# Tail of the mixture-of-experts layer: how the last block's residual rows reach the SBUF tile that the final sum uses

A Trainium2 kernel in Tile, reviewed for correctness before it was run.

## The reference

~~~python
import numpy as np
import jax
import jax.numpy as jnp
def _softmax(x, axis=-1):
    return jax.nn.softmax(x, axis=axis)
def _gelu(x):
    return jax.nn.gelu(x, approximate=True)
def _silu(x):
    return jax.nn.silu(x)
def _sigmoid(x):
    return jax.nn.sigmoid(x)
def _layernorm(x, axis=-1, eps=1e-05):
    m = jnp.mean(x, axis=axis, keepdims=True)
    v = jnp.var(x, axis=axis, keepdims=True)
    return (x - m) / jnp.sqrt(v + eps)
def _scatter_add(tgt, idx, src, axis=0):
    return tgt.at[idx].add(src)
def _segment_sum(src, seg, n):
    return jax.ops.segment_sum(src, seg, n)
kernel_name = 'mk_adaln_ffn_d2_seqx_r4_6b55d6'
def setup_inputs(seed: int=0):
    np.random.seed(seed)
    _w = jnp.asarray
    def _rec_inputs():
        import jax
        import jax.numpy as jnp
        _rk = jax.random.key(seed)
        x = -0.000125 + 0.9999 * jax.random.normal(jax.random.fold_in(_rk, 1), (16, 256, 512), jnp.float32)
        _lenS = 256 - jax.random.randint(jax.random.fold_in(_rk, 7), (16,), 0, max(1, 256 // 4) + 1, jnp.int32)
        _lenS2 = 256 - jax.random.randint(jax.random.fold_in(_rk, 8), (16,), 0, max(1, 256 // 4) + 1, jnp.int32)
        cond_2048 = 7.82532e-05 + 0.0100527 * jax.random.normal(jax.random.fold_in(_rk, 11), (16, 512), jnp.float32)
        return (x, cond_2048)
    x, cond_2048 = _rec_inputs()
    def _L0_cond_setup():
        import jax, jax.numpy as jnp
        import numpy as np
        NUM_BLOCKS = 8
        NUM_LAYERS = 4
        EPS = 1e-06
        key = jax.random.key(seed)
        ks = jax.random.split(key, 6)
        B, S, H = (4, 1024, 512)
        inputs = jax.random.normal(ks[0], (B, S, H), dtype=jnp.float32)
        query_vectors = jax.random.normal(ks[1], (NUM_LAYERS, H), dtype=jnp.float32) * 0.01
        lim = float(np.sqrt(6.0 / (H + H)))
        Wk = jax.random.uniform(ks[2], (H, H), minval=-lim, maxval=lim, dtype=jnp.float32)
        Wo = jax.random.uniform(ks[3], (H, H), minval=-lim, maxval=lim, dtype=jnp.float32)
        rms_weight = jnp.ones((H,), dtype=jnp.float32)
        ln_gamma = jnp.ones((H,), dtype=jnp.float32)
        ln_beta = jnp.zeros((H,), dtype=jnp.float32)
        return {'inputs': inputs, 'layer_idx': 1, 'rms_weight': rms_weight, 'query_vectors': query_vectors, 'Wk': Wk, 'Wo': Wo, 'ln_gamma': ln_gamma, 'ln_beta': ln_beta}
    _L0_cond_all = _L0_cond_setup()
    _L0_cond_in = {k: v for k, v in _L0_cond_all.items() if k in ('rms_weight', 'Wk', 'Wo', 'ln_gamma', 'ln_beta')}
    del _L0_cond_all
    def _L0_ffn_setup():
        import jax, jax.numpy as jnp
        import numpy as np
        N_EMBD = 512
        D_FF = 4 * N_EMBD
        BATCH, SEQ = (4, 512)
        EPS = 1e-05
        def rmsnorm(x):
            return x * jax.lax.rsqrt(jnp.mean(x * x, axis=-1, keepdims=True) + 1e-06)
        def activation_quant(x):
            scale = 127.0 / jnp.clip(jnp.max(jnp.abs(x), axis=-1, keepdims=True), EPS, None)
            return jnp.clip(jnp.round(x * scale), -128, 127) / scale
        def weight_quant(w):
            scale = 1.0 / jnp.clip(jnp.mean(jnp.abs(w)), EPS, None)
            return jnp.clip(jnp.round(w * scale), -1, 1) / scale
        def bitlinear(x, w):
            xn = rmsnorm(x)
            xq = xn + jax.lax.stop_gradient(activation_quant(xn) - xn)
            wq = w + jax.lax.stop_gradient(weight_quant(w) - w)
            return jnp.einsum('bsi,oi->bso', xq, wq)
        key = jax.random.key(seed)
        k0, k1, k2, k3 = jax.random.split(key, 4)
        x = jax.random.normal(k0, (BATCH, SEQ, N_EMBD), dtype=jnp.float32)
        s_in = 1.0 / np.sqrt(N_EMBD)
        s_ff = 1.0 / np.sqrt(D_FF)
        w1 = jax.random.normal(k1, (D_FF, N_EMBD), dtype=jnp.float32) * s_in
        w2 = jax.random.normal(k2, (D_FF, N_EMBD), dtype=jnp.float32) * s_in
        w3 = jax.random.normal(k3, (N_EMBD, D_FF), dtype=jnp.float32) * s_ff
        return {'x': x, 'w1': w1, 'w2': w2, 'w3': w3}
    _L0_ffn_all = _L0_ffn_setup()
    _L0_ffn_in = {k: v for k, v in _L0_ffn_all.items() if k in ('w1', 'w2', 'w3')}
    del _L0_ffn_all
    def _L1_cond_setup():
        import jax, jax.numpy as jnp
        import numpy as np
        key = jax.random.key(seed)
        k1, k2 = jax.random.split(key)
        B, T, C, K = (4, 1024, 512, 4)
        x = jax.random.normal(k1, (B, T, C), dtype=jnp.float32)
        w = jax.random.normal(k2, (K, 1, C), dtype=jnp.float32) * 0.1
        return {'x': x, 'w': w}
    _L1_cond_all = _L1_cond_setup()
    _L1_cond_in = {k: v for k, v in _L1_cond_all.items() if k in ()}
    del _L1_cond_all
    def _L1_ffn_setup():
        import jax, jax.numpy as jnp
        import numpy as np
        K_TOP = 2
        key = jax.random.key(seed)
        k0, k1, k2 = jax.random.split(key, 3)
        B, S, D, E, F = (4, 512, 512, 8, 512)
        x = jax.random.normal(k0, (B, S, D), dtype=jnp.float32)
        Wr = jax.random.normal(k1, (D, E), dtype=jnp.float32) * 0.02
        We = jax.random.normal(k2, (E, D, F), dtype=jnp.float32) * 0.02
        be = jnp.zeros((E, F), dtype=jnp.float32)
        return {'x': x, 'Wr': Wr, 'We': We, 'be': be}
    _L1_ffn_all = _L1_ffn_setup()
    _L1_ffn_in = {k: v for k, v in _L1_ffn_all.items() if k in ('Wr', 'We', 'be')}
    del _L1_ffn_all
    return {'x': x, 'cond_2048': cond_2048, 'L0_cond_rms_weight': _L0_cond_in['rms_weight'], 'L0_cond_Wk': _L0_cond_in['Wk'], 'L0_cond_Wo': _L0_cond_in['Wo'], 'L0_cond_ln_gamma': _L0_cond_in['ln_gamma'], 'L0_cond_ln_beta': _L0_cond_in['ln_beta'], 'L0_ffn_w1': _L0_ffn_in['w1'], 'L0_ffn_w2': _L0_ffn_in['w2'], 'L0_ffn_w3': _L0_ffn_in['w3'], 'L1_ffn_Wr': _L1_ffn_in['Wr'], 'L1_ffn_We': _L1_ffn_in['We'], 'L1_ffn_be': _L1_ffn_in['be']}
def reference(x, cond_2048, L0_cond_rms_weight, L0_cond_Wk, L0_cond_Wo, L0_cond_ln_gamma, L0_cond_ln_beta, L0_ffn_w1, L0_ffn_w2, L0_ffn_w3, L1_ffn_Wr, L1_ffn_We, L1_ffn_be):
    import jax
    import jax.numpy as jnp
    def _L0_cond_ref(inputs, layer_idx, rms_weight, query_vectors, Wk, Wo, ln_gamma, ln_beta):
        import jax, jax.numpy as jnp
        import numpy as np
        NUM_BLOCKS = 8
        NUM_LAYERS = 4
        EPS = 1e-06
        B, S, H = inputs.shape
        block_size = max(1, S // NUM_BLOCKS)
        n_blocks = S // block_size
        block_repr = inputs.reshape(B, n_blocks, block_size, H).sum(axis=2)
        keys = jnp.einsum('bnh,kh->bnk', block_repr, Wk)
        rms = jnp.sqrt(jnp.mean(keys * keys, axis=-1, keepdims=True) + EPS)
        keys = keys / rms * rms_weight
        q = query_vectors[layer_idx]
        scores = jnp.einsum('bnh,h->bn', keys, q)
        attn = jax.nn.softmax(scores, axis=-1)
        attended = jnp.einsum('bn,bnh->bh', attn, block_repr)
        attended = jnp.broadcast_to(attended[:, None, :], (B, S, H))
        proj = jnp.einsum('bsh,kh->bsk', attended, Wo)
        x = inputs + proj
        mu = jnp.mean(x, axis=-1, keepdims=True)
        var = jnp.mean((x - mu) ** 2, axis=-1, keepdims=True)
        out = (x - mu) / jnp.sqrt(var + EPS) * ln_gamma + ln_beta
        return out
    def _L0_ffn_ref(x, w1, w2, w3):
        import jax, jax.numpy as jnp
        import numpy as np
        N_EMBD = 512
        D_FF = 4 * N_EMBD
        BATCH, SEQ = (4, 512)
        EPS = 1e-05
        def rmsnorm(x):
            return x * jax.lax.rsqrt(jnp.mean(x * x, axis=-1, keepdims=True) + 1e-06)
        def activation_quant(x):
            scale = 127.0 / jnp.clip(jnp.max(jnp.abs(x), axis=-1, keepdims=True), EPS, None)
            return jnp.clip(jnp.round(x * scale), -128, 127) / scale
        def weight_quant(w):
            scale = 1.0 / jnp.clip(jnp.mean(jnp.abs(w)), EPS, None)
            return jnp.clip(jnp.round(w * scale), -1, 1) / scale
        def bitlinear(x, w):
            xn = rmsnorm(x)
            xq = xn + jax.lax.stop_gradient(activation_quant(xn) - xn)
            wq = w + jax.lax.stop_gradient(weight_quant(w) - w)
            return jnp.einsum('bsi,oi->bso', xq, wq)
        h = jax.nn.silu(bitlinear(x, w1)) * bitlinear(x, w2)
        return bitlinear(h, w3)
    def _L1_cond_ref(x, w):
        import jax, jax.numpy as jnp
        import numpy as np
        K = w.shape[0]
        C = x.shape[-1]
        y = jax.lax.conv_general_dilated(x, w, window_strides=(1,), padding=[(K - 1, 0)], dimension_numbers=('NHC', 'HIO', 'NHC'), feature_group_count=C)
        return y
    def _L1_ffn_ref(x, Wr, We, be):
        import jax, jax.numpy as jnp
        import numpy as np
        K_TOP = 2
        logits = jnp.einsum('bsd,de->bse', x, Wr)
        w, sel = jax.lax.top_k(logits, K_TOP)
        w = jax.nn.softmax(w, axis=-1)
        E = We.shape[0]
        gate = jnp.einsum('bsk,bske->bse', w, jax.nn.one_hot(sel, E, dtype=w.dtype))
        out = jnp.zeros(x.shape[:2] + (We.shape[2],), dtype=x.dtype)
        for e in range(E):
            out = out + gate[..., e:e + 1] * (jnp.einsum('bsd,df->bsf', x, We[e]) + be[e])
        return out
    x = x + _L0_ffn_ref(_L0_cond_ref(x, 1, L0_cond_rms_weight, cond_2048, L0_cond_Wk, L0_cond_Wo, L0_cond_ln_gamma, L0_cond_ln_beta), L0_ffn_w1, L0_ffn_w2, L0_ffn_w3)
    x = x + _L1_ffn_ref(_L1_cond_ref(x, cond_2048[:, None, :]), L1_ffn_Wr, L1_ffn_We, L1_ffn_be)
    return x
_drawn_inputs = setup_inputs
def setup_inputs(seed=0):
    import zlib
    import numpy as np
    out = dict(_drawn_inputs(seed))
    spreads = {'L0_cond_rms_weight': (1.0, 0.2),
     'L0_cond_ln_gamma': (1.0, 0.2),
     'L0_cond_ln_beta': (0.0, 0.1),
     'L1_ffn_be': (0.0, 0.1)}
    factors = {'L1_ffn_We': 4.453}
    for name, (base, spread) in spreads.items():
        noise = np.random.default_rng([zlib.crc32(name.encode()), seed]).standard_normal(out[name].shape)
        drawn = base * np.exp(spread * noise) if base else spread * noise
        out[name] = jnp.asarray(drawn.astype(out[name].dtype))
    for name, factor in factors.items():
        out[name] = (out[name] * factor).astype(out[name].dtype)
    return out
~~~

## The kernel before

This version passed the check below.

Parts that the change does not touch are left out, as marked.

~~~python
from contextlib import ExitStack
import numpy as np
import concourse.bass as bass
import concourse.tile as tile
from concourse import mybir
from concourse._compat import with_exitstack
from concourse.bass_types import dram_disjoint_views
F32 = mybir.dt.float32
BF16 = mybir.dt.bfloat16
I32 = mybir.dt.int32
U32 = mybir.dt.uint32
F8 = mybir.dt.float8e4
ET = mybir.EngineType
AF = mybir.ActivationFunctionType
ALU = mybir.AluOpType
AX = mybir.AxisListType
P = 128
MAGIC = 12582912.0
BIG = 3.0e38
TOP = 2
PH = 8
NBLK = 8
FAR = 1.0e6
SPARE = PH
@with_exitstack
def adaln_ffn_kernel(ctx: ExitStack, tc: tile.TileContext, t: dict, out: bass.AP):
    nc = tc.nc
    x = t["x"]
    NB, _, _, C = x.shape
    B, NT = t["batch_of"].shape[1], NB * P * PH
    S = NT // B
    KC = C // P
    FF = t["w1T"].shape[1]
    KF = FF // P
    NF = FF // 512
    NE = t["We"].shape[0]
    RB = B // NB
    UR = P // RB
    UA = S // NBLK // PH
    AB = P // UA
    GC = P // PH
    NG = C // GC
    TAPS = t["cond"].shape[0]
    LAGS = TAPS // PH + 1
# ... lines 45 to 47 left out
    ROW = C + 4
    UPDATES = range(1, NB + 1)
    NS = TOP * NT // P + NE - 1
    S_KEEP = TOP * PH * (NB - 1) - (NE - 1)
    S_PURE = TOP * PH * (NB - 1) + NE - 1
    RS = NT + P
    const = ctx.enter_context(tc.tile_pool(name="const", bufs=1))
    small = ctx.enter_context(tc.tile_pool(name="small", bufs=2))
    xp = ctx.enter_context(tc.tile_pool(name="xp", bufs=2))
    first_c = tc.alloc_tile_pool(name="first_c", bufs=1, side="right")
    work = tc.alloc_tile_pool(name="work", bufs=2, side="right")
    dram = ctx.enter_context(tc.tile_pool(name="dram", bufs=1, space=bass.MemoryType.DRAM))
    ps_mm = ctx.enter_context(tc.tile_pool(name="ps_mm", bufs=4, space=bass.MemoryType.PSUM))
    ps_o = ctx.enter_context(tc.tile_pool(name="ps_o", bufs=1, space=bass.MemoryType.PSUM))
    ps_t = ctx.enter_context(tc.tile_pool(name="ps_t", bufs=2, space=bass.MemoryType.PSUM))
    ps_c = ctx.enter_context(tc.tile_pool(name="ps_c", bufs=1, space=bass.MemoryType.PSUM))
    def psum(pool, shape, dtype=F32):
        return pool.tile(shape, dtype, name="acc_ps", tag="ps")
    sync = mybir.DependencyInfo(mybir.DependencyClass.Sync, mybir.DependencyReason.DATA)
    in_turn = mybir.DependencyInfo(mybir.DependencyClass.NoSync, mybir.DependencyReason.DATA)
    def given(pool, name, shape, engine):
        it = pool.tile(shape, F32, name=name)
# ... lines 70 to 72 left out
    ident16 = const.tile([P, P], BF16, name="ident16")
    nc.vector.tensor_copy(ident16, ident)
    ones = const.tile([P, P], F32, name="ones")
    nc.vector.memset(ones, 1.0)
    neg_half = const.tile([P, 2], F32, name="neg_half")
    nc.vector.memset(neg_half, -0.5)
    neg_magic = const.tile([P, 1], F32, name="neg_magic")
    nc.vector.memset(neg_magic, -MAGIC)
    w1q = first_c.tile([P, KC, FF], F8, name="w1q")
    w2q = first_c.tile([P, KC, FF], F8, name="w2q")
    w3q = first_c.tile([P, KF, C], F8, name="w3q")
    wm = [const.tile([P, 1], F32, name=f"wm{i}") for i in range(3)]
    gamma = first_c.tile([P, C], F32, name="gamma")
    beta = first_c.tile([P, C], F32, name="beta")
    def inv_sqrt(y, a):
        return nc.gpsimd.tensor_tensor(y, a, neg_half[: a.shape[0], : a.shape[1]], ALU.pow)
    proj_d = dram.tile([B, C], F32, name="proj_d")
    routed = nc.dram_tensor("routed", (NE * RS + P, ROW), F32, kind="Internal").ap()
# ... lines 91 to 96 left out
    x1_d = dram.tile([P, PH, C], F32, name="x1_d")
    kept = nc.dram_tensor("kept", (NT + (NS - S_KEEP) * P, C), F32, kind="Internal").ap()
    from_kept, *keep_v = dram_disjoint_views(kept[:, :], 1 + NS - S_KEEP)
    keep_v = iter(keep_v)
    X = [None] * NB
    def load_x(n, engine):
        X[n] = xp.tile([P, PH, C], F32, tag="x", name="xt")
        for p in range(0, PH, 2):
            engine.dma_start(out=X[n][:, p : p + 2, :], in_=x_v[n][:, p : p + 2, :])
    cond = tc.alloc_tile_pool(name="cond", bufs=1)
    load_x(0, nc.sync)
    wk = cond.tile([P, KC, C], F32, name="wk")
    nc.sync.dma_start(out=wk, in_=t["WkT"].rearrange("(k p) f -> p k f", p=P))
    blk = given(cond, "blk", [P, t["blk"].shape[1]], nc.scalar)
    key_w, query = [cond.tile([AB * (NB - 1), C], F32, name=name) for name in ("key_w", "query")]
# ... lines 112 to 114 left out
    wo = cond.tile([P, KC, C], F32, name="wo")
    big = tc.alloc_tile_pool(name="big", bufs=8)
    EIGHTH = [P, KC, 512]
    def order_behind(late, *early):
        for it in early:
            tc.add_manual_dep(late.ins, it.ins.name, in_turn, reason="an engine's order")
    class Weight:
        def __init__(self, i, name, wq, by_rows):
            self.i, self.wq, self.by_rows = i, wq, by_rows
            self.width = wq.shape[1] * wq.shape[2]
            self.st = [big.tile(EIGHTH, F32, tag="big", name="st") for _ in range(4)]
            self.part = small.tile([P, 4], F32, tag="part", bufs=3, name="part")
# ... lines 127 to 133 left out
        def abs_sum(self, c, engine):
# ... lines 135 to 137 left out
            junk = work.tile([P, 4, 512], BF16, tag="hq", name="junk")
            return nc.scalar.activation(junk, chunk, AF.Abs, accum_out=part)
        def scale_from_sums(self, *behind):
# ... lines 141 to 143 left out
            tot = small.tile([P, 1], F32, tag="s1", bufs=3)
            nc.vector.tensor_reduce(tot, tot_ps, AX.X, ALU.add)
            nc.vector.tensor_scalar(wm[self.i], tot, 1.0 / (P * self.width), 1e-5, ALU.mult, ALU.max)
            self.scale = const.tile([P, 1], F32, name=f"wscale{self.i}")
# ... lines 148 to 165 left out
    def phase_sum(xs):
        it = cond.tile([P, C], F32, name="phase_sum")
# ... lines 168 to 170 left out
    def attention(n0, n1, xs):
        R = (n1 - n0) * AB
# ... lines 173 to 175 left out
        brT = cond.tile([P, KC, R], F32, tag="brT")
        br = cond.tile([R, C], F32, tag="br")
# ... lines 178 to 202 left out
        sq = cond.tile([R, C], F32, tag="sq")
        kss = cond.tile([R, 1], F32, tag="kss")
        marks["kss", n0] = nc.scalar.activation(sq, k_ps, AF.Square, accum_out=kss)
        kw = cond.tile([R, C], F32, tag="kw")
        nc.vector.tensor_tensor(kw, k_ps, key_w[:R], ALU.mult)
        krms = cond.tile([R, 1], F32, tag="krms")
        marks["krms", n0] = nc.vector.tensor_scalar(krms, kss, 1.0 / C, 1e-6, ALU.mult, ALU.add)
        inv_sqrt(krms, krms)
        score = cond.tile([R, 1], F32, tag="score")
# ... lines 212 to 222 left out
        row = cond.tile(rows, F32, tag="row")
        scores = row_ps.rearrange("o (b n) -> o b n", n=NBLK)
        rmax = cond.tile([1, nb, 1], F32, tag="rmax")
        nc.vector.tensor_reduce(rmax, scores, AX.X, ALU.max)
        nc.vector.tensor_tensor(row, scores, rmax.broadcast_to(rows), ALU.subtract)
        rexp = cond.tile(rows, F32, tag="rexp")
        marks["exp", n0] = nc.scalar.activation(rexp, row, AF.Exp)
        rsum = cond.tile([1, nb, 1], F32, tag="rsum")
        nc.vector.tensor_reduce(rsum, rexp, AX.X, ALU.add)
        nc.vector.reciprocal(rsum, rsum)
        attn = cond.tile(rows, F32, tag="attn")
# ... lines 234 to 239 left out
        col = small.tile([R, 1], F32, tag="s1", bufs=3)
        nc.vector.tensor_copy(col, col_ps)
        amat = cond.tile([R, nb], F32, tag="amat")
# ... lines 243 to 248 left out
        if n0 == 0:
            each = [P, KC, UR, nb]
            att = cond.tile(each, F32, tag="att_each")
            nc.vector.tensor_copy(att, att_ps.unsqueeze(2).broadcast_to(each))
            att = att.rearrange("p k u b -> p k (u b)")
        else:
            att = cond.tile([P, KC, nb], F32, tag="att")
# ... lines 256 to 263 left out
        if n0 == 0:
            pbs[0] = work.tile([P, C], F32, tag="pb", bufs=1, name="pb")
            pb_ps.append(proj_ps)
        else:
            proj = cond.tile([nb, C], F32, tag="proj")
# ... lines 269 to 271 left out
    def quant_scale(ss, mx, width, n):
        ms = small.tile([P, n], F32, tag=f"ms{n}")
        nc.gpsimd.tensor_scalar(ms, ss, 1.0 / width, 1e-6, ALU.mult, ALU.add)
        r = small.tile([P, n], F32, tag=f"r{n}")
        inv_sqrt(r, ms)
        am = small.tile([P, n], F32, tag=f"am{n}")
        nc.vector.tensor_tensor(am, mx, r, ALU.mult)
        dq = small.tile([P, n], F32, tag=f"dq{n}")
        nc.vector.tensor_scalar(dq, am, 1e-5, 1.0 / 127.0, ALU.max, ALU.mult)
        iq = small.tile([P, n], F32, tag=f"iq{n}")
        nc.vector.reciprocal(iq, dq)
        sc = small.tile([P, n], F32, tag=f"sc{n}")
# ... lines 284 to 288 left out
    def layernorm(i):
        n, p0 = divmod(2 * i, PH)
        if p0 == 0 and n > 0:
            pbs[n] = work.tile([P, C], F32, tag="pb", bufs=1, name="pb")
# ... lines 293 to 297 left out
        y = work.tile([P, 2, C], F32, tag="y", bufs=1)
        st = small.tile([P, 2, 6], F32, tag="bn")
        mv = small.tile([P, 2, 2], F32, tag="mv")
# ... lines 301 to 307 left out
        ve = small.tile([P, 2], F32, tag="ve")
        nc.gpsimd.tensor_scalar(ve, mv[:, :, 1], 1e-6, 1.0, ALU.add, ALU.mult)
        rstd = small.tile([P, 2], F32, tag="rstd")
        inv_sqrt(rstd, ve)
        q = work.tile([P, 2, C], BF16, tag="q", bufs=1)
        ss = small.tile([P, 2], F32, tag="ss")
# ... lines 314 to 318 left out
        mx = small.tile([P, 2], F32, tag="mx")
# ... lines 320 to 326 left out
    def turn_q(i):
# ... lines 328 to 332 left out
        qTs[i] = work.tile([P, KC, 2 * P], BF16, tag="qT", name="qT")
        nc.scalar.copy(qTs[i], qT_ps)
        for w in range(2):
            c = small.tile([P, 2], F32, tag=f"c{w}", name="c")
            nc.vector.tensor_scalar(c, dq, wm[w], None, ALU.mult)
            norm[i].append(c)
    def glu(m, f):
        i, j = divmod(m, 2)
        if f == 0:
            hs[m] = work.tile([P, FF], F32, tag="h", name="h")
# ... lines 343 to 354 left out
    def quant_h(m):
        h = hs.pop(m)
        hq = hqs[m] = work.tile([P, FF], BF16, tag="hq", name="hq")
        hss = small.tile([P, 1], F32, tag="hss")
        nc.scalar.activation(hq, h, AF.Square, accum_out=hss)
        hmx = small.tile([P, 1], F32, tag="hmx")
# ... lines 361 to 365 left out
    def turn_h(m):
        hq = hqs.pop(m)
        hdq = c3s[m]
        c3s[m] = small.tile([P, 1], F32, tag="c3", bufs=3, name="c3")
# ... lines 370 to 372 left out
        for hf in range(2):
# ... lines 374 to 376 left out
            hqT = work.tile([P, half, P], BF16, tag="hqT", name="hqT")
            nc.scalar.copy(hqT, hT_ps)
            hqTs[m].append(hqT)
    def down(m):
# ... lines 381 to 391 left out
        if p % 2:
            pair = slice(p - 1, p + 1)
            if n == NB - 1:
                nc.sync.dma_start(out=x1_d[:, pair, :], in_=X[n][:, pair, :])
            else:
                stored.append(nc.sync.dma_start(out=out_x1_v[n][:, pair, :], in_=X[n][:, pair, :]))
    out_x1_v = out_x1[0:NT, :].rearrange("(n u p) c -> n u p c", u=P, p=PH)
    NM = NB * PH
    STEPS, AHEAD = 6 * PH, 6 + 2
# ... lines 401 to 454 left out
    for n in range(2, NB):
        xs = []
        for p in range(0, PH, KC):
            half = big.tile(EIGHTH, F32, tag="big", name="later")
# ... lines 459 to 492 left out
    last = ctx.enter_context(tc.tile_pool(name="last", bufs=1))
    we = last.tile([P, NE, KC, C], F32, name="we")
    for e in range(NE):
        nc.gpsimd.dma_start(out=we[:, e], in_=t["We"][e].rearrange("(k p) f -> p k f", p=P))
    wr = last.tile([P, KC, NE], F32, name="wr")
# ... lines 498 to 504 left out
    table = last.tile([P, 3], F32, name="table")
    def empty_rows(pool):
        it = pool.tile([P, ROW], F32, tag="y", bufs=1, name="empty")
# ... lines 508 to 514 left out
    conv_p = ctx.enter_context(tc.tile_pool(name="conv_p", bufs=2))
    moe = ctx.enter_context(tc.tile_pool(name="moe", bufs=2))
    tabp = ctx.enter_context(tc.tile_pool(name="tabp", bufs=1))
    G4 = 4
    HALO = (LAGS - 1) * RB
    haloed = [conv_p.tile([P, G4, HALO + P], F32, name=f"xT{i}", bufs=1) for i in range(2)]
    for xT in haloed:
        nc.gpsimd.memset(xT[:, :, 0:HALO], 0.0)
    def conv(n, banks, pool, ahead):
# ... lines 524 to 535 left out
        def load_taps(c):
            taps[c] = []
            for g in range(c * G4, (c + 1) * G4):
                taps[c].append(
                    pools[pool].tile([P, LAGS, P], F32, tag="taps", bufs=ahead, name="taps")
                    if c > 0 else conv_p.tile([P, LAGS, P], F32, tag="taps", bufs=5, name="taps")
# ... lines 542 to 561 left out
    CONV_STEPS = 2 + NG // G4
    full = [P, PH, NE]
    both = [P, TOP, PH, NE]
    def top(v, sel):
        m = small.tile([P, PH, 1], F32, tag="m")
        nc.vector.tensor_reduce(m, v, AX.X, ALU.max)
        eq = tabp.tile(full, F32, tag="eq")
        nc.vector.tensor_tensor(eq, v, m.broadcast_to(full), ALU.is_equal)
        nc.vector.tensor_tensor(eq, eq, descend.unsqueeze(1).broadcast_to(full), ALU.mult)
        lead = small.tile([P, PH, 1], F32, tag="lead")
# ... lines 572 to 576 left out
    def route(n, pool, pays):
# ... lines 578 to 580 left out
        def turn(p):
# ... lines 582 to 584 left out
            cvTs[p] = moe.tile([P, KC, P], F32, tag="xT", name="cvT")
# ... lines 586 to 597 left out
        lg = tabp.tile(full, F32, tag="lg")
        nc.vector.tensor_copy(lg, lg_ps)
        sel = tabp.tile(both, F32, tag="sel")
# ... lines 601 to 603 left out
        dm = small.tile([P, PH, 1], F32, tag="dm")
        nc.vector.tensor_tensor(dm, m1, m2, ALU.subtract)
        th = small.tile([P, PH], F32, tag="th")
        nc.scalar.activation(th, dm.rearrange("p j o -> p (j o)"), AF.Tanh, scale=0.5)
        ends = tabp.tile([P, TOP, PH, ROW - C], F32, tag="ends")
# ... lines 609 to 617 left out
        picked = tabp.tile(full, F32, tag="picked")
        nc.vector.tensor_tensor(picked, sel[:, 0], sel[:, 1], ALU.add)
        sums = picked
        for d in (1, 2, 4):
            nxt = tabp.tile(full, F32, tag=f"sums{d % 4}")
# ... lines 623 to 630 left out
        at = tabp.tile([P, NE], F32, tag="at")
        nc.vector.tensor_tensor(at, rk_ps[:, 0, :], base, ALU.add)
        nxt = state["next"] = small.tile([P, NE], F32, tag="next", name="nxt")
# ... lines 634 to 637 left out
        slot = tabp.tile([P, TOP, PH], U32, tag="slot")
# ... lines 639 to 642 left out
        for p in range(PH):
            if p == PH // 2:
                tabs[n + 1] = tabulate(rhs)
            for i in range(TOP):
                pay = pools[pool].tile([P, ROW], F32, tag="pay", bufs=pays, name="pay")
# ... lines 648 to 654 left out
    ROUTE_STEPS = 1 + PH + 1 + PH
    nc.vector.memset(table, 0.0)
    def append(n, first):
        end = tabp.tile([P, NE], F32, tag="t_end", bufs=2)
        start = state["listed"]
        if start is None:
            start = tabp.tile([P, 1], F32, tag="t_zero")
            nc.vector.memset(start, 0.0)
        nc.vector.tensor_tensor_scan(end, ones[:, 0:NE], n, start, ALU.mult, ALU.add)
        beg = tabp.tile([P, NE], F32, tag="t_beg")
        nc.vector.tensor_tensor(beg, end, n, ALU.subtract)
        state["listed"] = end[:, NE - 1 : NE]
        gt = tabp.tile([P, NE], F32, tag="t_gt")
        nc.vector.tensor_scalar(gt, end, part_no[:, 0:1], None, ALU.is_gt)
        hit = tabp.tile([P, NE], F32, tag="t_hit")
        nc.vector.scalar_tensor_tensor(hit, beg, part_no[:, 0:1], gt, ALU.is_le, ALU.mult)
        off = tabp.tile([P, NE], F32, tag="t_off")
        nc.vector.scalar_tensor_tensor(off, beg, -float(P), first, ALU.mult, ALU.add)
        nc.vector.tensor_scalar(off, off, part_no[:, 1:2], None, ALU.add)
        new = tabp.tile([P, 3], F32, tag="t_new")
        hit3 = tabp.tile([P, 3, NE], F32, tag="t_hit3")
# ... lines 676 to 680 left out
    def listing(n):
        final = n == NB
        filled = tabp.tile([P, NE], F32, tag="t_filled")
        nc.vector.tensor_tensor(filled, state["next"], region, ALU.subtract)
        if final:
            behind_i = tabp.tile([P, NE], I32, tag="t_behind")
            nc.vector.tensor_copy(behind_i, state["next"])
        low = tabp.tile([P, NE], F32, tag="t_low")
        nc.vector.tensor_scalar(low, filled, 1.0 / P, -0.5 + 0.5 / P, ALU.mult, ALU.add)
        nc.vector.tensor_scalar(low, low, MAGIC, None, ALU.add)
        tiles = tabp.tile([P, NE], F32, tag="t_tiles", bufs=2)
        nc.vector.tensor_scalar(tiles, low, -MAGIC, None, ALU.add)
        def row_of(tiles):
            it = tabp.tile([P, NE], F32, tag="t_first")
            nc.vector.scalar_tensor_tensor(it, tiles, float(P), region, ALU.mult, ALU.add)
            return it
        def partial():
            it = tabp.tile([P, NE], F32, tag="t_some", bufs=2)
# ... lines 699 to 708 left out
        else:
            n_new = tabp.tile([P, NE], F32, tag="t_n")
# ... lines 711 to 717 left out
        if final:
# ... lines 719 to 726 left out
            unlisted = tabp.tile([P, NE], F32, tag="t_n")
            nc.vector.tensor_tensor(unlisted, tiles, before, ALU.is_ge)
            nc.vector.tensor_tensor(some, some, unlisted, ALU.mult)
            append(some, row_of(tiles))
            none = tabp.tile([P, 1], F32, tag="t_none")
            nc.vector.tensor_scalar(none, table[:, 2:3], -1.0, 1.0, ALU.mult, ALU.add)
            nc.vector.scalar_tensor_tensor(
                table[:, 0:1], none, float(NE * RS), table[:, 0:1], ALU.mult, ALU.add
            )
        rhs = tabp.tile([P, 2, NS], F32, tag="t_rhs", name="rhs")
        for i in range(2):
            nc.vector.tensor_scalar(rhs[:, i, :], ident[:, 0:NS], table[:, i : i + 1], None, ALU.mult)
        return rhs
    def tabulate(rhs):
        sp_ps = psum(ps_o, [P, 2, NS])
        nc.tensor.matmul(
            sp_ps.rearrange("p a s -> p (a s)"), lhsT=ones, rhs=rhs.rearrange("p a s -> p (a s)"),
            start=True, stop=True,
        )
        tab = tabp.tile([P, 2, NS], I32, tag="t_tab", bufs=2)
        nc.vector.tensor_copy(tab, sp_ps)
        return tab
    class Adds:
        def __init__(self):
            self.before = []
        def __call__(self, ye, idx, *after):
            d = nc.gpsimd.indirect_dma_start(
                out=next(add_v), out_offset=bass.IndirectOffsetOnAxis(ap=idx, axis=0),
                in_=ye, in_offset=None, compute_op=ALU.add,
            )
            for it in (*self.before, *after):
                tc.add_manual_dep(d.ins, it.ins.name, sync, reason="one by one into the output's rows")
            self.before = [d]
    adds = Adds()
    keeps = []
    def experts(s0, s1, tab, rows_in, written, pool, ahead, results):
        keeping = s0 >= S_KEEP
        why = "the table holds rows and experts of its own making"
        pool = pools[pool]
        got = {}
        held = []
        def load(s):
            xg = pool.tile([P, ROW], F32, tag="xg", bufs=ahead, name="xg")
            r = nc.values_load(
                tab[0:1, 0, s : s + 1], engines=[ET.SP], min_val=0, max_val=NE * RS,
                skip_runtime_bounds_check_because=why,
            )
            d = nc.sync.dma_start(out=xg, in_=to_read[bass.ds(r, P), :])
            for it in written:
                tc.add_manual_dep(d.ins, it.ins.name, sync, reason="the rows of full tiles are there")
            got[s] = [xg]
        def turn(s):
            xg = got[s].pop(0)
            xT_ps = psum(ps_t, [P, KC, P])
            for k in range(KC):
                nc.tensor.transpose(xT_ps[:, k, :], xg[:, bass.ts(k, P)], ident)
            xT = moe.tile([P, KC, P], F32, tag="xT", name="xT")
            if biases is None:
                nc.scalar.copy(xT, xT_ps)
            else:
                nc.vector.tensor_copy(xT, xT_ps)
            ends = small.tile([P, ROW - C], F32, tag="xe", bufs=3, name="xe")
            nc.vector.tensor_copy(ends, xg[:, C:ROW])
            oi = small.tile([P, TOP], U32, tag="oi", bufs=20, name="oi")
            if s < S_PURE:
                spare = part_no[:, 2 + s % SPARE : 3 + s % SPARE]
                nc.vector.scalar_tensor_tensor(
                    oi[:, 0:1], ends[:, 0:1], spare, ends[:, 1:2], ALU.min, ALU.min
                )
            if keeping:
                spare = part_no[:, 2 + s - s0 : 3 + s - s0]
                nc.vector.tensor_scalar(oi[:, 1:2], ends[:, TOP : TOP + 1], spare, None, ALU.min)
            got[s] += [xT, ends, oi]
        def load_bias(s):
            e = nc.values_load(
                tab[0:1, 1, s : s + 1], engines=[ET.SP], min_val=0, max_val=NE - 1,
                skip_runtime_bounds_check_because=why,
            )
            bias = moe.tile([P, C], F32, tag="bias", bufs=2, name="bias")
            nc.sync.dma_start(
                out=bias, in_=t["be"][bass.ds(e, 1), :].rearrange("o c -> (o c)").partition_broadcast(P)
            )
            got[s].append(bias)
        for s in range(s0, min(s0 + ahead, s1)):
            load(s)
        turn(s0)
        yield
        late_y = None
        for s in range(s0, s1):
            if s + ahead < s1:
                load(s + ahead)
            if biases is None:
                load_bias(s)
            if s + 1 < s1:
                turn(s + 1)
            yield
            xT, ends, oi, *bias = got.pop(s)
            e = nc.values_load(
                tab[0:1, 1, s : s + 1], engines=[ET.PE], min_val=0, max_val=NE - 1,
                skip_runtime_bounds_check_because=why,
            )
            e_ps = psum(ps_mm, [P, C])
            for k in range(KC):
                last_mm = nc.tensor.matmul(
                    e_ps, lhsT=xT[:, k, :], rhs=we[:, bass.ds(e, 1), k, :].rearrange("p o f -> p (o f)"),
                    start=(k == 0), stop=(k == KC - 1),
                )
                if k == 1:
                    yield
            if keeping and s < S_PURE:
                if (s - s0) % PH == 0:
                    late_y = xp.tile([P, PH, C], F32, tag="x", name="late_y")
                ye = late_y[:, (s - s0) % PH, :]
            else:
                ye = pool.tile([P, C], F32, tag="ye", bufs=results, name="ye")
            if biases is None:
                bias = bias[0]
            else:
                e = nc.values_load(
                    tab[0:1, 1, s : s + 1], engines=[ET.DVE], min_val=0, max_val=NE - 1,
                    skip_runtime_bounds_check_because=why,
                )
                bias = biases[:, bass.ds(e, 1), :].rearrange("p o f -> p (o f)")
            nc.vector.scalar_tensor_tensor(ye, bias, ends[:, TOP + 1 : ROW - C], e_ps, ALU.mult, ALU.add)
            if s < S_PURE:
                held.append((ye, oi))
            if keeping:
                keeps.append(nc.gpsimd.indirect_dma_start(
                    out=next(keep_v), out_offset=bass.IndirectOffsetOnAxis(ap=oi[:, 1:2], axis=0),
                    in_=ye, in_offset=None,
                ))
                wanted = (s - s0 + 1) % 3 > 0 or s + 1 == s1
                left = 0 if s + 1 == s1 else max(len(held) - 1, 0)
            else:
                wanted, left = True, s + 1 < s1
            while wanted and len(held) > left:
                y, i = held.pop(0)
                adds(y, i[:, 0:1], last_mm, *rows_in)
                rows_in = []
            yield
    def steps(s0, s1):
        return 1 + 3 * (s1 - s0)
    def total():
        halves = []
        for i in range(TOP):
            halves.append(xp.tile([P, PH, C], F32, tag="x", name="y_kept"))
            rows = from_kept[i * P * PH : (i + 1) * P * PH, :].rearrange("(u p) c -> u p c", p=PH)
            for p in range(0, PH, 2):
                d = nc.sync.dma_start(out=halves[i][:, p : p + 2, :], in_=rows[:, p : p + 2, :])
                for it in keeps:
                    tc.add_manual_dep(d.ins, it.ins.name, sync, reason="all results are there")
        for half in halves:
            for p in range(0, PH, 2):
                acc = x1[:, p : p + 2, :]
                nc.vector.tensor_tensor(acc, acc, half[:, p : p + 2, :], ALU.add)
                if half is halves[-1]:
                    nc.scalar.dma_start(out=out_x1_v[NB - 1][:, p : p + 2, :], in_=acc)
    def behind(n, banks, pool, pays, ahead):
        yield from conv(n, banks, pool, ahead)
        yield from route(n, pool, pays)
        if n + 2 < NB:
            load_x(n + 2, nc.sync)
    behind_steps = CONV_STEPS + ROUTE_STEPS
    pools = {"moe": moe, "conv": conv_p}
    biases = None
    done = 0
    moe_steps, moe_part = 0, None
    for n in range(1, NB + 1):
        if n < NB:
            streams = [(behind_steps * 2, behind(n - 1, ps_c, "conv", 2, 5))]
            streams.append((STEPS, part(first_layer, STEPS)))
            if moe_part is not None:
                streams.append((moe_steps, moe_part))
            together(*streams)
        else:
            now = done + 3
            rest = behind(n - 1, ps_mm, "route", 4, 10)
            next(rest)
            first = experts(done, now, tab, rows_in, written, "moe", 3, 2)
            together((AHEAD, first_layer), (steps(done, now), first))
            done = now
            work.release()
            first_c.release()
            tail = pools["tail"] = ctx.enter_context(tc.tile_pool(name="tail", bufs=1, side="right"))
            biases = tail.tile([P, NE, C], F32, name="biases")
            route_p = pools["route"] = tc.alloc_tile_pool(name="route_p", bufs=1, side="right")
            next(rest)
            nc.scalar.dma_start(
                out=biases.rearrange("p e c -> p (e c)"),
                in_=t["be"].rearrange("e c -> (e c)").partition_broadcast(P),
            )
            moe_steps, moe_part = steps(done, S_KEEP), experts(done, S_KEEP, tab, rows_in, written, "tail", 6, 6)
            done = S_KEEP
            head = CONV_STEPS + 1 + PH + 1
            for _ in range(2):
                next(rest)
            together((head - 4, part(rest, head - 4)), (9, part(moe_part, 9)))
            together((behind_steps - head, rest), (moe_steps - 9, moe_part))
            route_p.release()
            x1_p = ctx.enter_context(tc.tile_pool(name="x1_p", bufs=1, side="right"))
            x1 = x1_p.tile([P, PH, C], F32, name="x1")
            nc.sync.dma_start(out=x1, in_=x1_d)
        end = NS if n == NB else TOP * PH * n - (NE - 1)
        moe_steps, tab = steps(done, end), tabs[n]
        rows_in, written = list(stored[: PH // 2 * n]), list(routings)
        if n == NB - 1:
            continue
        moe_part = experts(done, end, tab, rows_in, written, *(("tail", 6, 6) if n == NB else ("moe", 3, 2)))
        done = end
    for _ in moe_part:
        pass
    total()
def _constants(b, s, ne):
    p = np.arange(P)
    nt = b * s
    nb = nt // (P * PH)
    rb = b // nb
    ab = rb * NBLK
    blk = np.zeros((P, ab * (2 * nb - 3)), np.float32)
    blk[p, ab * (nb - 2) + p % rb * NBLK + p // rb // (P // ab)] = 1.0
    batch_of = (p[:, None] // NBLK == np.arange(b)[None, :]).astype(np.float32)
    descend = np.broadcast_to(np.arange(ne, 0, -1, dtype=np.float32), (P, ne))
    e = np.broadcast_to(np.arange(ne, dtype=np.float32), (P, ne))
    n, ph = np.divmod(np.arange(nt // P), PH)
    spare = [nt + P * i + p for i in range(TOP * PH + 2 * (ne - 1))]
    return {
        "ident": np.eye(P, dtype=np.float32),
        "blk": blk,
        "batch_of": batch_of,
        "descend": descend,
        "before": (p[:, None] < p[None, :]).astype(np.float32),
        "ids": (n[None, :] * P * PH + p[:, None] * PH + ph[None, :]).astype(np.float32),
        "region": e * (nt + P),
        "index": e,
        "part_no": np.stack([p, P * p, *spare], 1).astype(np.float32),
    }
def _toeplitz(taps):
    n, c = taps.shape
    gc = P // PH
    lags = n // PH + 1
    t = np.zeros((PH, gc, c // gc, lags, PH, gc), taps.dtype)
    ch = np.arange(gc)
    for i in range(PH):
        for o in range(PH):
            for lag in range(lags):
                d = PH * lag + o - i
                if 0 <= d < n:
                    t[i, ch, :, lag, o, ch] = taps[n - 1 - d].reshape(gc, c // gc)
    return t.reshape(P, c // gc, lags, P)
def kernel(**inputs):
    import concourse.bacc as bacc
    from concourse.bass_utils import run_bass_kernel_spmd
    a = {k: np.asarray(v) for k, v in inputs.items()}
    x, we = a["x"], a["L1_ffn_We"]
    b, s, c = x.shape
    rb = P * PH // s
    given = {
        "x": x.reshape(b // rb, rb, s // PH, PH, c).transpose(0, 2, 1, 3, 4).reshape(-1, P, PH, c),
        "cond": a["cond_2048"],
        "toep": _toeplitz(a["cond_2048"]),
        "key_w": a["L0_cond_rms_weight"],
        "query": a["cond_2048"][1],
        "WkT": a["L0_cond_Wk"].T,
        "WoT": a["L0_cond_Wo"].T,
        "ln_g": a["L0_cond_ln_gamma"],
        "ln_b": a["L0_cond_ln_beta"],
        "w1T": a["L0_ffn_w1"].T,
        "w2T": a["L0_ffn_w2"].T,
        "w3T": a["L0_ffn_w3"].T,
        "Wr": a["L1_ffn_Wr"],
        "We": we,
        "be": a["L1_ffn_be"],
        **_constants(b, s, we.shape[0]),
    }
    given = {k: np.ascontiguousarray(v) for k, v in given.items()}
    nc = bacc.Bacc("TRN2", target_bir_lowering=False, num_devices=1)
    t = {
        k: nc.dram_tensor(f"in_{k}", v.shape, mybir.dt.from_np(v.dtype), kind="ExternalInput").ap()
        for k, v in given.items()
    }
    n = b * s
    out = nc.dram_tensor(
        "out_0", (n + SPARE * P, c), mybir.dt.from_np(x.dtype), kind="ExternalOutput"
    ).ap()
    with tile.TileContext(nc) as tc:
        adaln_ffn_kernel(tc, t, out)
    r = run_bass_kernel_spmd(nc, [{f"in_{k}": v for k, v in given.items()}], core_ids=[0])
    y = r.results[0]["out_0"][:n].reshape(b // rb, s // PH, rb, PH, c)
    return np.ascontiguousarray(y.transpose(0, 2, 1, 3, 4)).reshape(x.shape)
~~~

## The change

The kernel ends by summing, for the last 1024 tokens, the first layer's result and the two kept expert results of each token, then storing the sum to the output. The change trims the data movement ahead of that sum. It keeps the right-side pool `x1_p` and the tile `x1` as the accumulator, but no longer issues a 2 MiB transfer on the SP queue while the last expert tiles are still running.

~~~diff
--- before.py
+++ after.py
@@ -924,9 +924,8 @@
             together((behind_steps - head, rest), (moe_steps - 9, moe_part))
             route_p.release()
             x1_p = ctx.enter_context(tc.tile_pool(name="x1_p", bufs=1, side="right"))
             x1 = x1_p.tile([P, PH, C], F32, name="x1")
-            nc.sync.dma_start(out=x1, in_=x1_d)
         end = NS if n == NB else TOP * PH * n - (NE - 1)
         moe_steps, tab = steps(done, end), tabs[n]
         rows_in, written = list(stored[: PH // 2 * n]), list(routings)
         if n == NB - 1:
~~~

## The check

The check is the build for the chip, then a run in the instruction-level simulator with its race detector on. The run must end, and the outputs must be finite and agree with the reference within bounds. The ways it can end:

A. it passes
B. a data race: two accesses to the same memory (SBUF, PSUM or DRAM) that nothing orders, a PSUM bank conflict among them
C. a semaphore race: a wait that different increments can meet, or an increment or clear that is not ordered with a wait and can change what the wait sees
D. deadlock or hang: instructions wait on each other for ever, whether the build finds the cycle, the simulator stops, or the run times out
E. NaN or inf turns up in an output or on the way
F. wrong values: finite, but they differ from the reference by more than the check allows
G. a read of memory that was never written or still holds another tile's data, or an access out of bounds
H. the build refuses the kernel: no space, an operand or instruction that the hardware rules do not allow, or a check of the builder such as low-precision accumulation
I. the chip stops the program with an error

## The review, before the run

Sizes: B = 16, S = 256, C = 512, PH = 8 and P = 128. So NT = 4096, NB = 4, NE = 8, NS = 71, S_KEEP = 41 and S_PURE = 55.

**The tile `x1` (least trusted).** It is [128, 8, 512] fp32, 16 KiB per partition, allocated in `x1_p` after `route_p.release()`. Before the change its only producer was `nc.sync.dma_start(out=x1, in_=x1_d)`. In the code shown, the one remaining user is `total()`:

`acc = x1[:, p : p + 2, :]`
`nc.vector.tensor_tensor(acc, acc, half[:, p : p + 2, :], ALU.add)`

There are eight such adds, from two halves and four values of p. For `halves[0]` each of the four slices is read as an operand before anything has written it. The add's own write comes after its read, so it does not initialise the operand. No memset, copy or DMA fills `x1` anywhere else. `x1` is bound before the last expert tiles and `total()` run, and no line of the omitted ranges runs after that binding.

**What those bytes hold.** `tail` stays open below `x1_p` on the right side. It holds `biases` at 16 KiB, six `xg` at about 2 KiB, six `ye` at 2 KiB and one `empty` at about 2 KiB, so about 42 KiB. `x1` therefore starts where `route_p` started. With LAGS = 3, ten `taps` buffers of 1.5 KiB take 15 KiB there, and four `pay` buffers take about 8 KiB more. The 16 KiB of `x1` lies over those released tiles, and before them over `work`.

The first add thus reads bytes that still belong to earlier tiles. The simulator refuses such a read. Any byte that no tile had written would hold NaN. Either way the same read is refused.

**Could the value be unneeded?** No. In `down`, blocks 0 to 2 store their residual into `out_x1_v[n]`, while block 3 stores only to `x1_d`. The output rows of block 3 are written by `nc.scalar.dma_start(out=out_x1_v[NB - 1]...)` from `acc`, so the residual must already be in `x1`. `X[3]` is no substitute: `conv` copies its result back into it. `x1_d` is now written and never read.

**Ordering.** The first access to `x1` also writes it, so slot allocation still makes it wait for the releases of the previous tiles. The adds and output stores on `x1` have tracked dependencies. The loads of `halves` carry manual dependencies on every entry of `keeps`. Removing one DMA creates no new unordered pair.

**Slots and deadlock.** `x1_p` has bufs=1 and one tile. The right-side stack order is unchanged: `route_p` is released before `x1_p` opens. `halves` takes two slots of tag "x" after the two `late_y` tiles, as before. No remaining wait depends on the removed load, so no cycle appears.

**Semaphores.** Every wait is generated by Tile. The manual edges in `load`, `Adds` and `total` name other instructions, none of them the removed DMA.

**Shapes and space.** `acc` is [128, 2, 512], the half slice matches and dtypes are fp32. SBUF allocation is the same as in the passing version. The tensor_tensor operands are all in SBUF at partition 0, so no operand rule is broken. A builder check on reading an unwritten tile could report the same defect earlier, but it would still be this uninitialised read.

**Numerics.** If the read were let through, stale taps and payload rows would be added to 1024 tokens, giving finite wrong values or NaN. The refusal at the read comes before any comparison.

**Untouched and safe.** The conv, routing, the table, the expert loop, the `Adds` chain and the `kept` writes are identical to the version that passed.

Chances: A 1%, B 1%, C 0%, D 2%, E 6%, F 4%, G 82%, H 4%, I 0%.

Forecast: G

## The result

The version read memory that it had not written, or went out of bounds.

~~~text
RuntimeError: Attempt to read data for sbuf tensor x1_8328 (id: 1407) accessed memory that's potentially conflicting with
  - taps_7545 (line 540, id: 1273)
  - taps_7573 (line 540, id: 1274)
  - taps_7575 (line 540, 
~~~

## The repair

A later version passed the same check. Against the failing version:

~~~diff
--- before.py
+++ after.py
@@ -861,32 +861,36 @@
                 wanted, left = True, s + 1 < s1
             while wanted and len(held) > left:
                 y, i = held.pop(0)
                 adds(y, i[:, 0:1], last_mm, *rows_in)
                 rows_in = []
             yield
     def steps(s0, s1):
         return 1 + 3 * (s1 - s0)
     def total():
+        x1 = []
+        for p in range(PH):
+            tag, bufs = ("xg", 6) if p < 6 else ("pay", 4)
+            x1.append(tail.tile([P, ROW], F32, tag=tag, bufs=bufs, name="x1")[:, 0:C])
+            nc.sync.dma_start(out=x1[p], in_=x1_d[:, p, :])
         halves = []
         for i in range(TOP):
             halves.append(xp.tile([P, PH, C], F32, tag="x", name="y_kept"))
             rows = from_kept[i * P * PH : (i + 1) * P * PH, :].rearrange("(u p) c -> u p c", p=PH)
             for p in range(0, PH, 2):
                 d = nc.sync.dma_start(out=halves[i][:, p : p + 2, :], in_=rows[:, p : p + 2, :])
                 for it in keeps:
                     tc.add_manual_dep(d.ins, it.ins.name, sync, reason="all results are there")
         for half in halves:
-            for p in range(0, PH, 2):
-                acc = x1[:, p : p + 2, :]
-                nc.vector.tensor_tensor(acc, acc, half[:, p : p + 2, :], ALU.add)
+            for p in range(PH):
+                nc.vector.tensor_tensor(x1[p], x1[p], half[:, p, :], ALU.add)
                 if half is halves[-1]:
-                    nc.scalar.dma_start(out=out_x1_v[NB - 1][:, p : p + 2, :], in_=acc)
+                    nc.scalar.dma_start(out=out_x1_v[NB - 1][:, p, :], in_=x1[p])
     def behind(n, banks, pool, pays, ahead):
         yield from conv(n, banks, pool, ahead)
         yield from route(n, pool, pays)
         if n + 2 < NB:
             load_x(n + 2, nc.sync)
     behind_steps = CONV_STEPS + ROUTE_STEPS
     pools = {"moe": moe, "conv": conv_p}
     biases = None
     done = 0
@@ -894,43 +898,39 @@
     for n in range(1, NB + 1):
         if n < NB:
             streams = [(behind_steps * 2, behind(n - 1, ps_c, "conv", 2, 5))]
             streams.append((STEPS, part(first_layer, STEPS)))
             if moe_part is not None:
                 streams.append((moe_steps, moe_part))
             together(*streams)
         else:
             now = done + 3
-            rest = behind(n - 1, ps_mm, "route", 4, 10)
+            rest = behind(n - 1, ps_mm, "tail", 4, 10)
             next(rest)
             first = experts(done, now, tab, rows_in, written, "moe", 3, 2)
             together((AHEAD, first_layer), (steps(done, now), first))
             done = now
             work.release()
             first_c.release()
             tail = pools["tail"] = ctx.enter_context(tc.tile_pool(name="tail", bufs=1, side="right"))
             biases = tail.tile([P, NE, C], F32, name="biases")
-            route_p = pools["route"] = tc.alloc_tile_pool(name="route_p", bufs=1, side="right")
             next(rest)
             nc.scalar.dma_start(
                 out=biases.rearrange("p e c -> p (e c)"),
                 in_=t["be"].rearrange("e c -> (e c)").partition_broadcast(P),
             )
             moe_steps, moe_part = steps(done, S_KEEP), experts(done, S_KEEP, tab, rows_in, written, "tail", 6, 6)
             done = S_KEEP
             head = CONV_STEPS + 1 + PH + 1
             for _ in range(2):
                 next(rest)
             together((head - 4, part(rest, head - 4)), (9, part(moe_part, 9)))
             together((behind_steps - head, rest), (moe_steps - 9, moe_part))
-            route_p.release()
-            x1_p = ctx.enter_context(tc.tile_pool(name="x1_p", bufs=1, side="right"))
-            x1 = x1_p.tile([P, PH, C], F32, name="x1")
         end = NS if n == NB else TOP * PH * n - (NE - 1)
         moe_steps, tab = steps(done, end), tabs[n]
         rows_in, written = list(stored[: PH // 2 * n]), list(routings)
         if n == NB - 1:
             continue
         moe_part = experts(done, end, tab, rows_in, written, *(("tail", 6, 6) if n == NB else ("moe", 3, 2)))
         done = end
     for _ in moe_part:
         pass
~~~

## Which parts matter

Each of these was run through the same check:

- only the part of the repair at lines 879 to 883 (from `for p in range(0, PH, 2):`) of the failing version: was refused by the build ("AssertionError: tensor_tensor partition size mismatch: AP[0] has 8 partitions, AP[2] has 128 partitions /   line 1010, in kernel: adaln_ffn_kernel(tc, t, out) /   line 936, in adaln_ffn_kernel: total()")
- only the part of the repair at lines 903 to 903 (from `rest = behind(n - 1, ps_mm, "route", 4, 10)`) of the failing version: was refused by the build ("ValueError: Not enough space for pool "x1_p" with 16 kb per partition, max_allocated=0 in MemoryType.SB. There was 2.65625 kb per partition left /   Pool allocated at kernel.py:926 /   line 1011, in kernel: adaln_ffn_kernel(tc, t, out)")
- the repair without its part at lines 912 to 912 (from `route_p = pools["route"] = tc.alloc_tile_pool(name="route_p", bufs=1, `) of the failing version: was refused by the build ("FailWithoutRetryException: tile pool 'route_p' is still open when its TileContext ends; release it before the context ends (for a tc.tile(), call free() on the tile) /   line 1011, in kernel: with tile.TileContext(nc) as tc:")

## Why

The change deletes one line, `nc.sync.dma_start(out=x1, in_=x1_d)`, which was the only write that filled `x1` before use. The allocation `x1 = x1_p.tile([P, PH, C], F32, name="x1")` stays, and so does the consumer in `total()`:

`acc = x1[:, p : p + 2, :]`
`nc.vector.tensor_tensor(acc, acc, half[:, p : p + 2, :], ALU.add)`

The order of events is as follows. For the last block, `route_p` is opened on the right side above `tail`, and its `taps` and `pay` tiles are written and read. `route_p.release()` frees that space, and `x1_p` is opened in the same place. The first instruction that touches `x1` is an add over `halves[0]`, which uses `acc` as both first operand and output. Its write gives the tile its slot, but the operand read finds bytes that the conv stage left there.

The sizes agree with the message. One `taps` tile is 3 × 128 × 4 = 1536 bytes per partition, and ten of them make 15 KiB. `x1` takes 8 × 512 × 4 = 16 KiB. The tool reports a read of `x1_8328` against `taps_7545`, `taps_7573` and `taps_7575`, all from line 540. Counting from the marked omissions, that line is the `pools[pool].tile([P, LAGS, P], F32, tag="taps", ...)` call, which serves `route_p` in the last block.

In the repair, the lines that remove the fault are the new ones at the head of `total()`, above all `nc.sync.dma_start(out=x1[p], in_=x1_d[:, p, :])`. Every column that an add reads is now loaded from `x1_d` first. This is a cure: the first layer's result is back in the sum, and the outputs agree with the reference. A memset of `x1` would remove the unwritten read but still leave that result out of the sum (not run).

The rest of the repair is a change of placement. It builds `x1` from slots of `tail` under the tags `xg` and `pay`, sends to `tail` the last block's taps and payload rows that went to `route_p`, drops `route_p` and `x1_p`, and adds one value of p at a time instead of two.

The part runs show how these pieces hang together:
- The new add loop alone fails with a partition mismatch of 8 against 128, because `x1[p]` on the old three-dimensional tile indexes the partition dimension away and leaves [8, 512], whose 8 is taken as the partition count.
- Moving the route stage to `tail` alone leaves 2.65625 kb where `x1_p` needs 16 kb.
- Keeping the `route_p` allocation without its release leaves a pool open at the end.

All three stopped in the build, so none of them tests the read itself.

The smallest repair is to put the deleted line back. That gives exactly the version before, which passed the same check, so the new placement is not needed for correctness.

The message is cut off. It does not show whether `pay` tiles were also listed, nor which trip of the loop was refused. The repair's new load without the pool changes was not run.

## On a chip

Yes, by the code: the sum for the last 1024 tokens would start from whatever `x1`'s bytes held, such as old conv taps, instead of the first layer's result, so those output rows would be wrong. No run on a chip is shown, and nothing shown says that the hardware would object to the read.

## The review in hindsight

The review forecast G and named the cause. The deciding step was to list every writer and reader of `x1`: "Before the change its only producer was `nc.sync.dma_start(out=x1, in_=x1_d)`", followed by the remark that the add's own write "comes after its read, so it does not initialise the operand".

It then placed the tile over the released `route_p` and counted 15 KiB of `taps` under the 16 KiB of `x1`. The tool's message names those `taps` tiles. It also closed the way out by showing that the output rows of block 3 come only from `acc`, so the value is needed.

It gave H 4% for a builder check that might stop first; the tool's message is instead the refused read that it expected. The evidence shows no real flaw.

## What to carry to other kernels

When a change removes a load, list every remaining writer of the destination tile and compare that list with its first reader. An in-place add such as `tensor_tensor(acc, acc, ...)` reads its operand before it writes it, so it never initialises an accumulator. Look also for the orphan at the other end: here, in the code printed, `x1_d` was still written and no longer read. A tile in a pool opened over a released one can start with another tile's bytes, and the simulator refuses a read of them such as this add's.
